# A change to a kernel

A Trainium2 kernel in raw Bass. Each change is traced through the code before it is run; then its result is given, and at the end why.

## The inputs

From the reference program:

~~~python
kernel_name = 'mk_prb_d1_jaxref_r4_1e4857'
~~~

The reference program's inputs, by name, type and shape:

~~~text
L0_attn_x: float32 [16, 512, 256]
L0_attn_Wk: float32 [256, 256]
L0_attn_bk: float32 [256]
L0_attn_Wq: float32 [256, 256]
L0_attn_bq: float32 [256]
L0_attn_Wv: float32 [256, 256]
L0_attn_bv: float32 [256]
L0_ffn_W_r: float32 [256, 256]
L0_ffn_W_k: float32 [256, 256]
L0_ffn_W_v: float32 [256, 256]
L0_ffn_mu_r: float32 [256]
L0_ffn_mu_k: float32 [256]
~~~

## The kernel

This version passes the check below. Lines that stand in the diff are not repeated here, as marked.

~~~python
from concourse import mybir
from contextlib import ExitStack
def attention_and_channel_mix_kernel(nc, x, Wk, bk, Wq, bq, Wv, bv, Wr, Wkf, Wvf, mu_r, mu_k, out):
    F32 = mybir.dt.float32
    F32R = mybir.dt.float32r
    ALU = mybir.AluOpType
    ACT = mybir.ActivationFunctionType
    AX = mybir.AxisListType
    B, S, D = x.shape
    P = 128
    NT = S // P
    NC = D // P
    EPS = 1e-5
# ... lines 14 to 20 stand in the diff
    PROB_TILES = ((3,), (2, 0), (1,))
# ... lines 22 to 35 stand in the diff
            return ctx.enter_context(nc.sbuf_tensor(name, shape, dt))
        def sem(name):
            return ctx.enter_context(nc.semaphore(name))
        x_all = sb("x_all", [P, B, NT, D])
        xn = sb("xn", [P, NT, D])
        xT = sb("xT", [P, NC, S + 2])
        x_hi, x_lo = sb("x_hi", [P, NC, S], F32R), sb("x_lo", [P, NC, S], F32R)
        x_first, t_first = sb("x_first", [P, NC, P]), sb("t_first", [P, NC, P])
        diff = sb("diff", [P, NC, S])
        mixk, mixr = sb("mixk", [P, NC, S]), sb("mixr", [P, NC, S])
# ... lines 46 to 86 stand in the diff
        b_loaded = {n: sem(f"b_loaded_{n}") for n in ("q", "k", "v")}
# ... lines 88 to 94 stand in the diff
        diff_ready = sem("diff_ready")
        mixk_ready, mixk_hi_ready, mixk_lo_ready = sem("mixk_ready"), sem("mixk_hi_ready"), sem("mixk_lo_ready")
        mixr_ready, mixr_hi_ready, mixr_lo_ready = sem("mixr_ready"), sem("mixr_hi_ready"), sem("mixr_lo_ready")
        t_ready, t_hi_ready, t_lo_ready = sem("t_ready"), sem("t_hi_ready"), sem("t_lo_ready")
        v_ready, v_hi_ready, v_lo_ready = sem("v_ready"), sem("v_hi_ready"), sem("v_lo_ready")
        masked = sem("masked")
# ... lines 101 to 117 stand in the diff
        W_SCALE = {"m": 1.0, "v": 1.0, "kf": 1.0, "r": 1.0, "vf": 0.5}
        def by_chunk(n):
            return psum[:, W_BANK[n], :].rearrange("p (c o) -> p c o", o=D)
        block = ctx.enter_context(nc.Block())
        x_v = x.rearrange("b (t p) d -> b p t d", p=P)
        out_v = out.rearrange("b (t p) d -> b p t d", p=P)
        @block.sync
        def _(sp):
            for h in range(2):
                sp.dma_start(x_all[:, 0, 2 * h:2 * h + 2, :], x_v[0, :, 2 * h:2 * h + 2, :]).then_inc(x0_loaded[h], 16)
            def load_w(n, w_in):
                sp.dma_start(raw[n][:, :, :], w_in.rearrange("(o p) c -> p o c", p=P)).then_inc(w_loaded[n], 16)
            load_w("kf", Wkf)
            load_w("v", Wv)
# ... lines 132 to 157 stand in the diff
            def three_passes(dst, parts):
                for n, ((s_hi, s_lo), (m_hi, m_lo)) in enumerate(parts):
                    nc.tensor.matmul(dst, s_hi, m_hi, start=(n == 0), stop=False)
                    nc.tensor.matmul(dst, s_hi, m_lo, start=False, stop=False)
                    last = nc.tensor.matmul(dst, s_lo, m_hi, start=False, stop=(n == len(parts) - 1))
# ... lines 163 to 192 stand in the diff
                    if i % 2 == 1:
                        last.then_inc(v_ready, 1)
            def transpose_w(n):
                for c in range(NC):
                    for o in range(NC):
                        last = nc.tensor.transpose(psum[:, W_BANK[n], c * D + o * P:c * D + (o + 1) * P],
                                                   raw[n][:, o, c * P:(c + 1) * P], ident[:, :])
                last.then_inc(w_ready, 1)
            pe.wait_ge(zeroed, 1)
            for _ in range(WARM_UP):
                nc.tensor.matmul(psum[:, 7, 0:2 * P], probs[:, 0:P], probs[:, 0:2 * P], start=True, stop=True)
            pe.wait_ge(consts_ready, 4)
            pe.wait_ge(w_loaded["kf"], 16)
            transpose_w("kf")
            pe.wait_ge(w_shifted["q"], 2)
            pe.wait_ge(w_shifted["k"], 2)
            for c in range(NC):
                for o in range(NC):
# ... lines 211 to 304 stand in the diff
                sc.dma_start(raw[n][:, :, :], w_in.rearrange("(o p) c -> p o c", p=P)).then_inc(w_loaded[n], 16)
            sc.preload_act_table(ACT.Exp)
            for n in ("q", "k", "v"):
                sc.wait_ge(w_loaded[n], 16)
                for o in range(NC):
                    nc.scalar.activation(scratch[n][:, o, :], raw[n][:, o, :], ACT.Copy,
                                         accum_out=row_total[:, QKV[n], o:o + 1]).then_inc(total_ready, 1)
            def whole_x(c):
                nc.scalar.activation(x_first[:, c, :], psum[:, XT_BANK[c], 0:P], ACT.Copy, bias=UNIT)
# ... lines 314 to 328 stand in the diff
                    sc.wait_ge(t_ready, 2 * b + d + 1)
                    nc.scalar.activation(t_first[:, d, :], psum[:, T_BANK[d], 0:P], ACT.Copy)
                    nc.scalar.activation(t_hi[:, d, :], psum[:, T_BANK[d], :], ACT.Copy).then_inc(t_hi_ready, 1)
# ... lines 332 to 339 stand in the diff
            def whole_w(n):
                nc.scalar.activation(raw[n][:, :, :], by_chunk(n), ACT.Copy, scale=W_SCALE[n]).then_inc(w_whole_ready, 1)
            upper_w("kf")
            whole_w("kf")
            upper_w("m")
            for c in range(NC):
                sc.wait_ge(xT_ready, c + 1)
                upper_x(c)
            for c in range(NC):
                sc.wait_ge(x_lo_ready, c + 1)
                whole_x(c)
            upper_w("v")
            upper_t(0)
            upper_w("r")
            whole_w("r")
            upper_w("vf")
            whole_w("vf")
# ... lines 357 to 423 stand in the diff
                last.then_inc(ready, 1)
            def lower_t(b, chunks=range(NC)):
                for d in chunks:
                    dv.wait_ge(t_hi_ready, 2 * b + d + 1)
                    nc.vector.tensor_tensor(t_lo[:, d, :], psum[:, T_BANK[d], :], f32(t_hi[:, d, :]),
                                            ALU.subtract).then_inc(t_lo_ready, 1)
# ... lines 430 to 437 stand in the diff
                                        ALU.subtract).then_inc(w_lo_ready, 1)
            def prepare(names, at):
                these = slice(QKV[names[0]], QKV[names[-1]] + 1)
                dv.wait_ge(total_ready, NC * (QKV[names[-1]] + 1))
                nc.vector.tensor_scalar(neg_mean_w[:, these, :], row_total[:, these, :], -1.0 / D, None, ALU.mult).then_inc(mean_ready, 1)
                for n in names:
                    dv.wait_ge(b_loaded[n], 16)
                dv.wait_ge(mean_ready, at)
                nc.vector.scalar_tensor_tensor(out=shift[:, these, :], in0=bias[:, these, :], scalar=UNIT,
                                               in1=neg_mean_w[:, these, :], op0=ALU.mult, op1=ALU.add).then_inc(shift_ready, 1)
                dv.wait_ge(shift_ready, at)
                for n in names:
# ... lines 450 to 540 stand in the diff
                gp.dma_start(bias[:, QKV[n], :], b_in.rearrange("(o p) -> p o", p=P),
                             allow_slow_non_contiguous=True).then_inc(b_loaded[n], 16)
            gp.memset(probs[:, 0:2 * P], 0.0).then_inc(zeroed, 1)
            gp.memset(neg_half[:, :], -0.5).then_inc(consts_ready, 1)
            gp.memset(xT[:, :, 0:1], 0.0).then_inc(consts_ready, 1)
            load_bias("q", bq)
            load_bias("k", bk)
            load_bias("v", bv)
            for tile in (ident, mask):
                gp.memset(tile[:, :], 0.0).then_inc(zeroed, 1)
            gp.wait_ge(zeroed, 3)
            gp.affine_select(out=ident[:, :], in_=ident[:, :], compare_op=ALU.not_equal, fill=1.0, base=0,
                             pattern=[[-1, P]], channel_multiplier=1).then_inc(consts_ready, 1)
            causal = mask[:, :].rearrange("p (a k) -> p a k", k=P)
            gp.affine_select(out=causal, in_=causal, compare_op=ALU.is_ge, fill=MASKED, base=0,
# ... lines 556 to 562 stand in the diff
            inverse_deviation(0)
            for n, m_in in (("k", mu_k), ("r", mu_r)):
                gp.dma_start(mu[n][:, :], m_in.rearrange("(c p) -> p c", p=P), allow_slow_non_contiguous=True).then_inc(mu_loaded, 16)
            def lower_w(n):
                gp.wait_ge(w_whole_ready, MIX_W_AT[n])
                nc.gpsimd.tensor_tensor(w_lo[n][:, :, :], raw[n][:, :, :], f32(w_hi[n][:, :, :]),
                                        ALU.subtract).then_inc(mix_w_lo_ready, 1)
            lower_w("kf")
            for c in range(NC):
# ... lines 572 to 609 stand in the diff
    import numpy as _np
    import concourse.bacc as _bacc
    from concourse import mybir as _mybir
    from concourse.bass_utils import run_bass_kernel_spmd as _run
    nc = _bacc.Bacc("TRN2", target_bir_lowering=False, num_devices=1)
    arrays, args = {}, []
    for name in _INS:
        a = _np.ascontiguousarray(inputs[name])
        arrays[f"in_{name}"] = a
        args.append(nc.dram_tensor(f"in_{name}", a.shape, _mybir.dt.from_np(a.dtype), kind="ExternalInput").ap())
    out = nc.dram_tensor("out_0", inputs["L0_attn_x"].shape, _mybir.dt.float32, kind="ExternalOutput").ap()
    attention_and_channel_mix_kernel(nc, *args, out)
    r = _run(nc, [arrays], core_ids=[0])
    return r.results[0]["out_0"]
~~~

## The check

Each version is built for the chip and then run in the instruction-level simulator with its race detector on. The run must end, and the outputs must be finite and agree with the reference within bounds. A version can fail by a data race, a semaphore race, a deadlock, NaN or inf, wrong values, a read of memory that it has not written, or a refusal by the build. The simulator fills memory that was never written with NaN and refuses most reads of bytes that still belong to an earlier tile.

## Change 1, to the kernel above

~~~diff
--- before.py
+++ after.py
@@ -14,7 +14,6 @@
     UNIT = float(D) ** -0.5
     MASKED = -1e30
     WARM_UP = 6
-    LOOP = (1, B - 2)
     PROB_AT = {3: 0, 2: 512, 0: 896, 1: 1024}
     PROB_COLS = 1280
     PROB_GROUPS = ((0, 512), (512, 1024), (1024, 1280))
@@ -22,14 +21,14 @@
     SCORES = {3: (0, 0), 2: (1, 0), 1: (2, 0), 0: (2, 256)}
     SCORE_ORDER = (3, 2, 1, 0)
     XT_BANK = (3, 4)
-    T_BANK = (5, 4)
     KEY_BANK = (5, 6)
     PROB_BANK = (7, 0, 1)
-    GATE_BANK = (2, 3)
-    ATTN_BANK = (4, 5)
-    FFN_BANK = (6, 7)
-    LAST_FFN_BANK = (6, 7, 0, 1)
-    V_BANK = (6, 7)
+    GATE_BANK = (2, 5)
+    T_BANK = (6, 3)
+    V_BANK = (4, 2)
+    FFN_BANK = (5, 7)
+    ATTN_BANK = (3, 6)
+    ATTN_ORDER = (3, 2, 1, 0)
     ctx = ExitStack()
     with ctx:
         def sb(name, shape, dt=F32):
@@ -46,41 +45,41 @@
         mixk_hi, mixk_lo = sb("mixk_hi", [P, NC, S], F32R), sb("mixk_lo", [P, NC, S], F32R)
         mixr_hi, mixr_lo = sb("mixr_hi", [P, NC, S], F32R), sb("mixr_lo", [P, NC, S], F32R)
         t_hi, t_lo = sb("t_hi", [P, NC, S], F32R), sb("t_lo", [P, NC, S], F32R)
-        v_hi, v_lo = sb("v_hi", [P, NT, D], F32R), sb("v_lo", [P, NT, D], F32R)
+        v_hi = [sb(f"v_hi{n}", [P, NT, D], F32R) for n in range(2)]
+        v_lo = [sb(f"v_lo{n}", [P, NT, D], F32R) for n in range(2)]
         probs = sb("probs", [P, PROB_COLS])
         pT_hi, pT_lo = sb("pT_hi", [P, PROB_COLS], F32R), sb("pT_lo", [P, PROB_COLS], F32R)
         relu = sb("relu", [P, NC, S])
         act = sb("act", [P, NC, S])
         act_hi, act_lo = sb("act_hi", [P, NC, S], F32R), sb("act_lo", [P, NC, S], F32R)
         gate = sb("gate", [P, NT, D])
-        attn = sb("attn", [P, NT, D])
-        ffn = sb("ffn", [P, NT, D])
-        y = sb("y", [P, NT, D])
         stats = sb("stats", [P, NT, 6])
         mv = sb("mv", [P, NT, 2])
         var_eps, rstd = sb("var_eps", [P, NT]), sb("rstd", [P, NT])
+        neg_mean, shift_x = sb("neg_mean", [P, NT]), sb("shift_x", [P, NT])
         neg_half = sb("neg_half", [P, NT])
         neg_max, row_sum, inv_sum = sb("neg_max", [P, NT]), sb("row_sum", [P, NT]), sb("inv_sum", [P, NT])
         ident = sb("ident", [P, P])
         mask = sb("mask", [P, 2 * P])
-        raw = {n: sb(f"raw_{n}", [P, NC, D]) for n in ("q", "k", "v")}
-        raw.update({"r": ffn[:, 0:2, :], "vf": ffn[:, 2:4, :], "kf": y[:, 0:2, :]})
+        raw = {n: sb(f"raw_{n}", [P, NC, D]) for n in ("q", "k", "v", "kf", "r", "vf")}
         QKV = {"q": 0, "k": 1, "v": 2}
         bias, shift = sb("bias", [P, 3, NC]), sb("shift", [P, 3, NC])
         row_total, neg_mean_w = sb("row_total", [P, 3, NC]), sb("neg_mean_w", [P, 3, NC])
         mu = {n: sb(f"mu_{n}", [P, NC]) for n in ("r", "k")}
-        scratch = {"q": gate[:, 0:2, :], "k": gate[:, 2:4, :], "v": attn[:, 0:2, :]}
+        scratch = {"q": gate[:, 0:2, :], "k": gate[:, 2:4, :], "v": relu[:, 0, :].rearrange("p (c o) -> p c o", o=D)}
         w_hi = {n: sb(f"w_hi_{n}", [P, NC, D], F32R) for n in ("m", "v", "kf", "r", "vf")}
         w_lo = {n: sb(f"w_lo_{n}", [P, NC, D], F32R) for n in ("m", "v", "kf", "r", "vf")}
         psum = ctx.enter_context(nc.psum_tensor("psum", [P, 8, 512], F32))
         def tile_of(banks, i):
             return psum[:, banks[i // 2], (i % 2) * D:(i % 2 + 1) * D]
+        def by_tile(bank):
+            return psum[:, bank, :].rearrange("p (t d) -> p t d", d=D)
         def score_tile(i, cols):
             bank, at = SCORES[i]
             return psum[:, bank, at:at + cols]
         def f32(ap):
             return ap.bitcast(F32)
-        x_loaded = sem("x_loaded")
+        x_loaded = [sem(f"x_loaded_{b}") for b in range(B)]
         x0_loaded = [sem(f"x0_loaded_{h}") for h in range(2)]
         y_stored = sem("y_stored")
         w_loaded = {n: sem(f"w_loaded_{n}") for n in ("q", "k", "v", "kf", "r", "vf")}
@@ -88,7 +87,7 @@
         mu_loaded = sem("mu_loaded")
         zeroed, consts_ready = sem("zeroed"), sem("consts_ready")
         stats_ready, mv_ready = sem("stats_ready"), sem("mv_ready")
-        var_ready, rstd_ready = sem("var_ready"), sem("rstd_ready")
+        var_ready, rstd_ready, shift_x_ready = sem("var_ready"), sem("rstd_ready"), sem("shift_x_ready")
         xn_ready = sem("xn_ready")
         xT_ready = sem("xT_ready")
         xT_copied, x_hi_ready, x_lo_ready = sem("xT_copied"), sem("x_hi_ready"), sem("x_lo_ready")
@@ -101,17 +100,17 @@
         scores_ready, max_ready, exp_ready = sem("scores_ready"), sem("max_ready"), sem("exp_ready")
         pT_ready, pT_hi_ready, pT_lo_ready = sem("pT_ready"), sem("pT_hi_ready"), sem("pT_lo_ready")
         inv_ready = sem("inv_ready")
-        attn_ready, attn_added = sem("attn_ready"), sem("attn_added")
+        attn_ready = sem("attn_ready")
         key_ready, relu_ready = sem("key_ready"), sem("relu_ready")
         act_ready, act_hi_ready, act_lo_ready = sem("act_ready"), sem("act_hi_ready"), sem("act_lo_ready")
         gate_ready, tanh_ready = sem("gate_ready"), sem("tanh_ready")
-        ffn_ready, ffn_gated = sem("ffn_ready"), sem("ffn_gated")
+        ffn_ready, ffn_gated, ffn_added = sem("ffn_ready"), sem("ffn_gated"), sem("ffn_added")
         y_ready = sem("y_ready")
         total_ready, mean_ready, shift_ready = sem("total_ready"), sem("mean_ready"), sem("shift_ready")
         w_shifted = {n: sem(f"w_shifted_{n}") for n in ("q", "k", "v")}
         w_ready, w_hi_ready, w_lo_ready = sem("w_ready"), sem("w_hi_ready"), sem("w_lo_ready")
         w_whole_ready, mix_w_lo_ready = sem("w_whole_ready"), sem("mix_w_lo_ready")
-        W_BANK = {"kf": 0, "m": 5, "v": 6, "r": 1, "vf": 2}
+        W_BANK = {"kf": 0, "m": 5, "v": 2, "r": 1, "vf": 7}
         W_AT = {n: i + 1 for i, n in enumerate(W_BANK)}
         ATTN_W_AT = {"m": 1, "v": 2}
         MIX_W_AT = {"kf": 1, "r": 2, "vf": 3}
@@ -132,26 +131,19 @@
             load_w("r", Wr)
             load_w("vf", Wvf)
             def load(b):
-                sp.dma_start(x_all[:, b, :, :], x_v[b]).then_inc(x_loaded, 16)
-            def load_ahead(b):
-                sp.wait_ge(x_loaded, 16 * b + 32)
-                load(b + 3)
-            def store(b):
-                sp.wait_ge(y_ready, 2 * b + 2)
-                sp.dma_start(out_v[b], y[:, :, :]).then_inc(y_stored, 16)
+                sp.dma_start(x_all[:, b, :, :], x_v[b]).then_inc(x_loaded[b], 16)
             load(1)
-            sp.wait_ge(x_loaded, 16)
+            sp.wait_ge(x_loaded[1], 16)
             load(2)
-            load_ahead(0)
-            store(0)
-            with sp.Fori(LOOP[0], B - 3) as b:
-                load_ahead(b)
-                store(b)
-            for b in (B - 3, B - 2):
-                store(b)
-            for t in range(NT):
-                sp.wait_ge(y_ready, 2 * (B - 1) + t + 1)
-                sp.dma_start(out_v[B - 1, :, t, :], y[:, t, :]).then_inc(y_stored, 16)
+            sp.wait_ge(x_loaded[2], 16)
+            for b in range(B - 1):
+                if b + 3 < B:
+                    load(b + 3)
+                sp.wait_ge(y_ready, 4 * b + 4)
+                sp.dma_start(out_v[b], x_all[:, b, :, :]).then_inc(y_stored, 16)
+            for n, i in enumerate(ATTN_ORDER):
+                sp.wait_ge(y_ready, 4 * (B - 1) + n + 1)
+                sp.dma_start(out_v[B - 1, :, i, :], x_all[:, B - 1, i, :]).then_inc(y_stored, 16)
             sp.wait_ge(y_stored, 16 * (B - 1 + NT))
         @block.tensor
         def _(pe):
@@ -163,30 +155,31 @@
                 return last
             def halves(hi, lo, c, cols):
                 return hi[:, c, cols], lo[:, c, cols]
-            def transpose_x(b, first=False):
+            def transpose_x(b):
                 pe.wait_ge(xn_ready, 4 * b + 4)
-                if not first:
-                    pe.wait_ge(tanh_ready, 2 * b - 2)
+                if b > 0:
+                    pe.wait_ge(y_ready, 4 * b - 4)
+                    pe.wait_ge(v_lo_ready, 2 * b - 1)
                 for c in range(NC):
                     for i in range(NT):
                         last = nc.tensor.transpose(psum[:, XT_BANK[c], i * P:(i + 1) * P],
                                                    xn[:, i, c * P:(c + 1) * P], ident[:, :])
                     last.then_inc(xT_ready, 1)
-            def project_t(b, first=False):
+            def project_t(b):
                 pe.wait_ge(x_hi_ready, 2 * b + 2)
                 pe.wait_ge(x_lo_ready, 2 * b + 2)
+                if b == 0:
+                    pe.wait_ge(xT_copied, NC)
+                else:
+                    pe.wait_ge(relu_ready, 2 * b)
                 for d in range(NC):
-                    if not first:
-                        pe.wait_ge(attn_added, 4 * b - 2 + 2 * d)
-                    elif d == 1:
-                        pe.wait_ge(xT_copied, NC)
                     three_passes(psum[:, T_BANK[d], :], [
                         (halves(w_hi["m"], w_lo["m"], c, slice(d * P, (d + 1) * P)), halves(x_hi, x_lo, c, slice(0, S)))
                         for c in range(NC)]).then_inc(t_ready, 1)
-            def project_v(b, first=False):
+            def project_v(b):
                 for i in range(NT):
-                    if i % 2 == 0 and not first:
-                        pe.wait_ge(ffn_gated, 2 * b - 1 + i // 2)
+                    if i == 2 and b > 0:
+                        pe.wait_ge(tanh_ready, 2 * b - 1)
                     last = three_passes(tile_of(V_BANK, i), [
                         (halves(x_hi, x_lo, c, slice(i * P, (i + 1) * P)), halves(w_hi["v"], w_lo["v"], c, slice(0, D)))
                         for c in range(NC)])
@@ -211,94 +204,99 @@
                     last = nc.tensor.matmul(psum[:, W_BANK["m"], c * D:(c + 1) * D], raw["k"][:, o, c * P:(c + 1) * P],
                                             raw["q"][:, o, :], start=(o == 0), stop=(o == NC - 1))
             last.then_inc(w_ready, 1)
-            transpose_x(0, first=True)
+            transpose_x(0)
             pe.wait_ge(w_shifted["v"], 2)
             transpose_w("v")
             for n in ("r", "vf"):
                 pe.wait_ge(w_loaded[n], 16)
                 transpose_w(n)
             pe.wait_ge(w_lo_ready, ATTN_W_AT["m"])
-            project_t(0, first=True)
+            project_t(0)
             pe.wait_ge(w_lo_ready, ATTN_W_AT["v"])
-            project_v(0, first=True)
-            def turn(b, following, first=False):
+            project_v(0)
+            def scores(b):
                 pe.wait_ge(t_lo_ready, 2 * b + 2)
                 for i in SCORE_ORDER:
-                    if first and i > 0:
+                    if b == 0 and i > 1:
                         pe.wait_ge(w_whole_ready, 4 - i)
                     if i == 1:
-                        pe.wait_ge(tanh_ready, 2 * b)
+                        pe.wait_ge(v_lo_ready, 2 * b + 2)
                     if i > 0:
-                        last = three_passes(score_tile(i, (i + 1) * P), [
+                        three_passes(score_tile(i, (i + 1) * P), [
                             (halves(x_hi, x_lo, c, slice(i * P, (i + 1) * P)), halves(t_hi, t_lo, c, slice(0, (i + 1) * P)))
-                            for c in range(NC)])
+                            for c in range(NC)]).then_inc(scores_ready, 1)
                     else:
                         for c in range(NC):
                             last = nc.tensor.matmul(score_tile(0, P), x_first[:, c, :], t_first[:, c, :],
                                                     start=(c == 0), stop=(c == NC - 1))
-                    if i != 1:
                         last.then_inc(scores_ready, 1)
-                if following:
-                    transpose_x(b + 1)
-                if first:
+            def keys(b):
+                if b == 0:
                     pe.wait_ge(mix_w_lo_ready, MIX_W_AT["kf"])
+                else:
+                    pe.wait_ge(ffn_gated, 2 * b)
+                    pe.wait_ge(y_ready, 4 * b)
                 pe.wait_ge(mixk_lo_ready, b + 1)
-                pe.wait_ge(v_lo_ready, 2 * b + 1)
                 for o in range(NC):
                     three_passes(psum[:, KEY_BANK[o], :], [
                         (halves(w_hi["kf"], w_lo["kf"], c, slice(o * P, (o + 1) * P)), halves(mixk_hi, mixk_lo, c, slice(0, S)))
                         for c in range(NC)]).then_inc(key_ready, 1)
-                pe.wait_ge(v_lo_ready, 2 * b + 2)
+            def transpose_probs(b):
+                if b == 0:
+                    pe.wait_ge(w_whole_ready, MIX_W_AT["vf"])
+                pe.wait_ge(exp_ready, 4 * b + 4)
                 for g, tiles in enumerate(PROB_TILES):
-                    if g == 0:
-                        pe.wait_ge(exp_ready, 4 * b + 1)
-                    if g == 1:
-                        pe.wait_ge(exp_ready, 4 * b + 4)
                     for i in tiles:
                         for j in range(i + 1):
                             at = PROB_AT[i] + j * P
                             last = nc.tensor.transpose(psum[:, PROB_BANK[g], at % 512:at % 512 + P],
                                                        probs[:, at:at + P], ident[:, :])
                     last.then_inc(pT_ready, 1)
-                if first:
+            def gates(b):
+                if b == 0:
                     pe.wait_ge(mix_w_lo_ready, MIX_W_AT["r"])
                 pe.wait_ge(mixr_lo_ready, b + 1)
                 for i in range(NT):
-                    if following and i == 2:
-                        pe.wait_ge(x_hi_ready, 2 * b + 3)
+                    if i == 2:
+                        pe.wait_ge(relu_ready, 2 * b + 1)
                     last = three_passes(tile_of(GATE_BANK, i), [
                         (halves(mixr_hi, mixr_lo, c, slice(i * P, (i + 1) * P)), halves(w_hi["r"], w_lo["r"], c, slice(0, D)))
                         for c in range(NC)])
                     if i % 2 == 1:
                         last.then_inc(gate_ready, 1)
-                if following:
-                    pe.wait_ge(x_hi_ready, 2 * b + 4)
-                pe.wait_ge(relu_ready, 2 * b + 2)
-                for n, i in enumerate((3, 2, 0, 1)):
-                    if i > 0:
-                        pe.wait_ge(pT_lo_ready, 3 * b + (3, 2, 1)[i - 1])
-                    last = three_passes(tile_of(ATTN_BANK, i), [
-                        ((pT_hi[:, PROB_AT[i] + j * P:PROB_AT[i] + (j + 1) * P], pT_lo[:, PROB_AT[i] + j * P:PROB_AT[i] + (j + 1) * P]),
-                         (v_hi[:, j, :], v_lo[:, j, :])) for j in range(i + 1)])
-                    if n % 2 == 1:
-                        last.then_inc(attn_ready, 1)
-                if first:
+            def channel_mix(b):
+                if b == 0:
                     pe.wait_ge(mix_w_lo_ready, MIX_W_AT["vf"])
                 pe.wait_ge(act_lo_ready, 2 * b + 2)
+                pe.wait_ge(tanh_ready, 2 * b + 2)
                 for i in range(NT):
-                    last = three_passes(tile_of(FFN_BANK, i) if following else psum[:, LAST_FFN_BANK[i], 0:D], [
+                    if i == 2:
+                        pe.wait_ge(pT_lo_ready, 3 * b + 1)
+                    last = three_passes(tile_of(FFN_BANK, i), [
                         (halves(act_hi, act_lo, c, slice(i * P, (i + 1) * P)), halves(w_hi["vf"], w_lo["vf"], c, slice(0, D)))
                         for c in range(NC)])
-                    if i % 2 == 1 or not following:
+                    if i % 2 == 1:
                         last.then_inc(ffn_ready, 1)
+            def attention(b):
+                pe.wait_ge(pT_lo_ready, 3 * b + 3)
+                pe.wait_ge(t_lo_ready, min(2 * b + 4, 2 * B))
+                for i in ATTN_ORDER:
+                    three_passes(tile_of(ATTN_BANK, i), [
+                        ((pT_hi[:, PROB_AT[i] + j * P:PROB_AT[i] + (j + 1) * P], pT_lo[:, PROB_AT[i] + j * P:PROB_AT[i] + (j + 1) * P]),
+                         (v_hi[b % 2][:, j, :], v_lo[b % 2][:, j, :])) for j in range(i + 1)]).then_inc(attn_ready, 1)
+            for b in range(B):
+                following = b + 1 < B
+                scores(b)
+                if following:
+                    transpose_x(b + 1)
+                keys(b)
+                transpose_probs(b)
+                gates(b)
                 if following:
                     project_t(b + 1)
                     project_v(b + 1)
-            turn(0, True, first=True)
-            with pe.Fori(*LOOP) as b:
-                turn(b, True)
-            turn(B - 2, True)
-            turn(B - 1, False)
+                channel_mix(b)
+                attention(b)
         @block.scalar
         def _(sc):
             for n, w_in in (("q", Wq), ("k", Wk)):
@@ -314,15 +312,21 @@
                 nc.scalar.activation(xT[:, c, 1:S + 1], psum[:, XT_BANK[c], :], ACT.Copy).then_inc(xT_copied, 1)
             def upper_x(c):
                 nc.scalar.activation(x_hi[:, c, :], psum[:, XT_BANK[c], :], ACT.Copy, bias=UNIT).then_inc(x_hi_ready, 1)
-            def copy_x(b):
+            def copy_x(b, c):
+                sc.wait_ge(xT_ready, 2 * b + c + 1)
                 sc.wait_ge(mixr_ready, b)
-                for c in range(NC):
-                    sc.wait_ge(xT_ready, 2 * b + c + 1)
-                    whole_x(c)
-                    upper_x(c)
-            def upper_mix(b, src, dst, src_ready, dst_ready, read):
+                whole_x(c)
+                upper_x(c)
+            def normalise(b):
+                sc.wait_ge(shift_x_ready, b + 1)
+                sc.wait_ge(xT_ready, 2 * b)
+                for t in range(NT):
+                    nc.scalar.activation(xn[:, t, :], x_all[:, b, t, :], ACT.Identity, bias=shift_x[:, t:t + 1],
+                                         scale=rstd[:, t:t + 1]).then_inc(xn_ready, 1)
+            def upper_mix(b, src, dst, src_ready, dst_ready, taken):
                 sc.wait_ge(src_ready, b + 1)
-                sc.wait_ge(read, 2 * b)
+                if b > 0:
+                    sc.wait_ge(taken, 2 * b)
                 nc.scalar.activation(dst[:, :, :], src[:, :, :], ACT.Copy).then_inc(dst_ready, 1)
             def upper_t(b):
                 for d in range(NC):
@@ -332,8 +336,7 @@
             def upper_v(b):
                 for h in range(2):
                     sc.wait_ge(v_ready, 2 * b + h + 1)
-                    nc.scalar.activation(v_hi[:, 2 * h:2 * h + 2, :], psum[:, V_BANK[h], :].rearrange("p (t d) -> p t d", d=D),
-                                         ACT.Copy).then_inc(v_hi_ready, 1)
+                    nc.scalar.activation(v_hi[b % 2][:, 2 * h:2 * h + 2, :], by_tile(V_BANK[h]), ACT.Copy).then_inc(v_hi_ready, 1)
             def upper_w(n):
                 sc.wait_ge(w_ready, W_AT[n])
                 nc.scalar.activation(w_hi[n][:, :, :], by_chunk(n), ACT.Copy, scale=W_SCALE[n]).then_inc(w_hi_ready, 1)
@@ -357,67 +360,70 @@
             upper_v(0)
             upper_mix(0, mixk, mixk_hi, mixk_ready, mixk_hi_ready, key_ready)
             upper_mix(0, mixr, mixr_hi, mixr_ready, mixr_hi_ready, gate_ready)
-            def turn(b, following):
+            normalise(1)
+            def exps(b):
                 for n, i in enumerate(SCORE_ORDER):
-                    sc.wait_ge(max_ready, 3 * b + min(n, 2) + 1)
+                    sc.wait_ge(max_ready, 4 * b + n + 1)
                     nc.scalar.activation(probs[:, PROB_AT[i]:PROB_AT[i] + (i + 1) * P], score_tile(i, (i + 1) * P), ACT.Exp,
                                          bias=neg_max[:, i:i + 1], accum_out=row_sum[:, i:i + 1]).then_inc(exp_ready, 1)
-                if following:
-                    copy_x(b + 1)
-                sc.wait_ge(act_ready, 2 * b)
+            def rectify(b, o):
+                sc.wait_ge(key_ready, 2 * b + o + 1)
+                if b > 0:
+                    sc.wait_ge(act_ready, 2 * b - 1 + o)
+                nc.scalar.activation(relu[:, o, :], psum[:, KEY_BANK[o], :], ACT.Relu).then_inc(relu_ready, 1)
+            for b in range(B):
+                following = b + 1 < B
+                exps(b)
                 for o in range(NC):
-                    sc.wait_ge(key_ready, 2 * b + o + 1)
-                    nc.scalar.activation(relu[:, o, :], psum[:, KEY_BANK[o], :], ACT.Relu).then_inc(relu_ready, 1)
+                    rectify(b, o)
+                    if following:
+                        copy_x(b + 1, o)
                 for g, (lo, hi) in enumerate(PROB_GROUPS):
                     sc.wait_ge(pT_ready, 3 * b + g + 1)
                     nc.scalar.activation(pT_hi[:, lo:hi], psum[:, PROB_BANK[g], 0:hi - lo], ACT.Copy).then_inc(pT_hi_ready, 1)
                 for o in range(NC):
-                    sc.wait_ge(act_ready, 2 * b + o + 1)
-                    nc.scalar.activation(act_hi[:, o, :], act[:, o, :], ACT.Copy).then_inc(act_hi_ready, 1)
-                sc.wait_ge(ffn_gated, 2 * b)
+                    sc.wait_ge(relu_ready, 2 * b + o + 1)
+                    nc.scalar.activation(act_hi[:, o, :], relu[:, o, :], ACT.Square).then_inc(act_hi_ready, 1)
+                if b > 0:
+                    sc.wait_ge(ffn_added, 2 * b)
                 for h in range(2):
                     sc.wait_ge(gate_ready, 2 * b + h + 1)
-                    nc.scalar.activation(gate[:, 2 * h:2 * h + 2, :], psum[:, GATE_BANK[h], :].rearrange("p (t d) -> p t d", d=D),
-                                         ACT.Tanh, scale=0.5).then_inc(tanh_ready, 1)
+                    nc.scalar.activation(gate[:, 2 * h:2 * h + 2, :], by_tile(GATE_BANK[h]), ACT.Tanh, scale=0.5).then_inc(tanh_ready, 1)
                 if following:
+                    upper_t(b + 1)
+                    upper_v(b + 1)
                     upper_mix(b + 1, mixk, mixk_hi, mixk_ready, mixk_hi_ready, key_ready)
                     upper_mix(b + 1, mixr, mixr_hi, mixr_ready, mixr_hi_ready, gate_ready)
-                    upper_t(b + 1)
-                    upper_v(b + 1)
-            turn(0, True)
-            with sc.Fori(*LOOP) as b:
-                turn(b, True)
-            turn(B - 2, True)
-            turn(B - 1, False)
+                if b + 2 < B:
+                    normalise(b + 2)
         @block.vector
         def _(dv):
-            def statistics(b, loaded):
+            def statistics(b):
                 for t in range(NT):
-                    loaded(t)
+                    if b == 0:
+                        dv.wait_ge(x0_loaded[t // 2], 16)
+                    elif t == 0:
+                        dv.wait_ge(x_loaded[b], 16)
                     nc.vector.bn_stats(stats[:, t, :], x_all[:, b, t, :]).then_inc(stats_ready, 1)
-            def aggregate(b):
+                dv.wait_ge(stats_ready, 4 * b + 4)
+                if b > 0:
+                    dv.wait_ge(shift_x_ready, b)
                 for t in range(NT):
                     nc.vector.bn_aggr(mv[:, t, :], stats[:, t, :]).then_inc(mv_ready, 1)
                 dv.wait_ge(mv_ready, 4 * b + 4)
+                nc.vector.tensor_scalar(neg_mean[:, :], mv[:, :, 0], -1.0, None, ALU.mult)
                 nc.vector.tensor_scalar(var_eps[:, :], mv[:, :, 1], EPS, None, ALU.add).then_inc(var_ready, 1)
-            def normalise(b, tiles=range(NT)):
-                if 0 in tiles:
-                    dv.wait_ge(rstd_ready, b + 1)
-                    dv.wait_ge(xT_ready, 2 * b)
-                for t in tiles:
-                    nc.vector.tensor_scalar(xn[:, t, :], x_all[:, b, t, :], mv[:, t, 0:1], rstd[:, t:t + 1],
-                                            ALU.subtract, ALU.mult).then_inc(xn_ready, 1)
             def difference(b):
                 dv.wait_ge(xT_copied, 2 * b + 2)
                 nc.vector.tensor_tensor(diff[:, :, :], xT[:, :, 1:S + 1], xT[:, :, 0:S], ALU.subtract).then_inc(diff_ready, 1)
-            def lower_x(b, whole):
-                for c in range(NC):
-                    dv.wait_ge(x_hi_ready, 2 * b + c + 1)
-                    nc.vector.scalar_tensor_tensor(out=x_lo[:, c, :], in0=whole(c), scalar=UNIT, in1=f32(x_hi[:, c, :]),
-                                                   op0=ALU.add, op1=ALU.subtract).then_inc(x_lo_ready, 1)
+            def lower_x(b, c, whole):
+                dv.wait_ge(x_hi_ready, 2 * b + c + 1)
+                nc.vector.scalar_tensor_tensor(out=x_lo[:, c, :], in0=whole, scalar=UNIT, in1=f32(x_hi[:, c, :]),
+                                               op0=ALU.add, op1=ALU.subtract).then_inc(x_lo_ready, 1)
             def mix(b, m, dst, ready, lo_ready):
                 dv.wait_ge(diff_ready, b + 1)
-                dv.wait_ge(lo_ready, b)
+                if b > 0:
+                    dv.wait_ge(lo_ready, b)
                 for c in range(NC):
                     last = nc.vector.scalar_tensor_tensor(out=dst[:, c, :], in0=diff[:, c, :], scalar=mu[m][:, c:c + 1],
                                                           in1=xT[:, c, 0:S], op0=ALU.mult, op1=ALU.add)
@@ -430,8 +436,8 @@
             def lower_v(b):
                 for h in range(2):
                     dv.wait_ge(v_hi_ready, 2 * b + h + 1)
-                    nc.vector.tensor_tensor(v_lo[:, 2 * h:2 * h + 2, :], psum[:, V_BANK[h], :].rearrange("p (t d) -> p t d", d=D),
-                                            f32(v_hi[:, 2 * h:2 * h + 2, :]), ALU.subtract).then_inc(v_lo_ready, 1)
+                    nc.vector.tensor_tensor(v_lo[b % 2][:, 2 * h:2 * h + 2, :], by_tile(V_BANK[h]),
+                                            f32(v_hi[b % 2][:, 2 * h:2 * h + 2, :]), ALU.subtract).then_inc(v_lo_ready, 1)
             def lower_w(n):
                 dv.wait_ge(w_hi_ready, W_AT[n])
                 nc.vector.tensor_tensor(w_lo[n][:, :, :], by_chunk(n), f32(w_hi[n][:, :, :]),
@@ -450,91 +456,68 @@
                     for o in range(NC):
                         nc.vector.tensor_scalar(raw[n][:, o, :], raw[n][:, o, :], shift[:, QKV[n], o:o + 1],
                                                 UNIT if n == "q" else 1.0, ALU.add, ALU.mult).then_inc(w_shifted[n], 1)
-            statistics(0, lambda t: dv.wait_ge(x0_loaded[t // 2], 16))
-            dv.wait_ge(stats_ready, 4)
-            aggregate(0)
+            statistics(0)
             prepare(("q", "k"), 1)
-            normalise(0)
+            dv.wait_ge(rstd_ready, 1)
+            for t in range(NT):
+                nc.vector.tensor_scalar(xn[:, t, :], x_all[:, 0, t, :], mv[:, t, 0:1], rstd[:, t:t + 1],
+                                        ALU.subtract, ALU.mult).then_inc(xn_ready, 1)
             dv.wait_ge(consts_ready, 4)
             prepare(("v",), 2)
             lower_w("m")
-            lower_x(0, lambda c: psum[:, XT_BANK[c], :])
-            statistics(1, lambda t: dv.wait_ge(x_loaded, 16))
+            for c in range(NC):
+                lower_x(0, c, psum[:, XT_BANK[c], :])
+            statistics(1)
             lower_w("v")
-            dv.wait_ge(stats_ready, 8)
-            aggregate(1)
             lower_t(0, (0,))
             dv.wait_ge(mu_loaded, 32)
             mix(0, "k", mixk, mixk_ready, mixk_lo_ready)
             lower_t(0, (1,))
             mix(0, "r", mixr, mixr_ready, mixr_lo_ready)
-            normalise(1)
             lower_v(0)
-            def turn(b, following, after_next):
+            def maxima(b):
                 for n, i in enumerate(SCORE_ORDER):
-                    if i > 0:
-                        dv.wait_ge(scores_ready, 3 * b + n + 1)
-                        bank, at = SCORES[i]
-                        diagonal = psum[:, bank, at + i * P:at + (i + (1 if i > 1 else 2)) * P]
-                        nc.vector.tensor_tensor(diagonal, diagonal, mask[:, 0:P if i > 1 else 2 * P], ALU.add).then_inc(masked, 1)
-                        dv.wait_ge(masked, 3 * b + n + 1)
-                    last = nc.vector.tensor_reduce(neg_max[:, i:i + 1], score_tile(i, (i + 1) * P), AX.X, ALU.max,
-                                                   negate=True)
-                    if i != 1:
-                        last.then_inc(max_ready, 1)
-                if after_next:
-                    statistics(b + 2, lambda t: dv.wait_ge(x_loaded, 16 * b + 32) if t == 0 else None)
-                    dv.wait_ge(stats_ready, 4 * b + 12)
+                    dv.wait_ge(scores_ready, 4 * b + n + 1)
+                    bank, at = SCORES[i]
+                    diagonal = psum[:, bank, at + i * P:at + (i + 1) * P]
+                    nc.vector.tensor_tensor(diagonal, diagonal, mask[:, 0:P], ALU.add).then_inc(masked, 1)
+                    dv.wait_ge(masked, 4 * b + n + 1)
+                    nc.vector.tensor_reduce(neg_max[:, i:i + 1], score_tile(i, (i + 1) * P), AX.X, ALU.max,
+                                            negate=True).then_inc(max_ready, 1)
+            def weigh(b):
+                dv.wait_ge(ffn_added, 2 * b + 2)
+                for n, i in enumerate(ATTN_ORDER):
+                    dv.wait_ge(attn_ready, 4 * b + n + 1)
+                    nc.vector.scalar_tensor_tensor(out=x_all[:, b, i, :], in0=tile_of(ATTN_BANK, i), scalar=inv_sum[:, i:i + 1],
+                                                   in1=x_all[:, b, i, :], op0=ALU.mult, op1=ALU.add).then_inc(y_ready, 1)
+            for b in range(B):
+                following = b + 1 < B
+                maxima(b)
+                if b + 2 < B:
+                    statistics(b + 2)
                 dv.wait_ge(exp_ready, 4 * b + 4)
                 nc.vector.reciprocal(inv_sum[:, :], row_sum[:, :]).then_inc(inv_ready, 1)
-                if after_next:
-                    aggregate(b + 2)
                 if following:
+                    for c in range(NC):
+                        lower_x(b + 1, c, xT[:, c, 1:S + 1])
                     difference(b + 1)
-                if after_next:
-                    normalise(b + 2, (0, 1))
                 for g, (lo, hi) in enumerate(PROB_GROUPS):
                     dv.wait_ge(pT_hi_ready, 3 * b + g + 1)
                     nc.vector.tensor_tensor(pT_lo[:, lo:hi], psum[:, PROB_BANK[g], 0:hi - lo], f32(pT_hi[:, lo:hi]),
                                             ALU.subtract).then_inc(pT_lo_ready, 1)
-                if after_next:
-                    normalise(b + 2, (2, 3))
                 if following:
-                    lower_x(b + 1, lambda c: xT[:, c, 1:S + 1])
                     mix(b + 1, "k", mixk, mixk_ready, mixk_lo_ready)
                     mix(b + 1, "r", mixr, mixr_ready, mixr_lo_ready)
-                dv.wait_ge(inv_ready, b + 1)
-                dv.wait_ge(y_ready, 2 * b)
-                for n, i in enumerate((3, 2, 0, 1)):
-                    dv.wait_ge(attn_ready, 2 * b + n // 2 + 1)
-                    nc.vector.scalar_tensor_tensor(out=attn[:, i, :], in0=tile_of(ATTN_BANK, i), scalar=inv_sum[:, i:i + 1],
-                                                   in1=x_all[:, b, i, :], op0=ALU.mult, op1=ALU.add).then_inc(attn_added, 1)
-                dv.wait_ge(tanh_ready, 2 * b + 2)
-                if following:
-                    for h in range(2):
-                        two = slice(2 * h, 2 * h + 2)
-                        dv.wait_ge(ffn_ready, 2 * b + h + 1)
-                        nc.vector.scalar_tensor_tensor(out=ffn[:, two, :], in0=gate[:, two, :], scalar=1.0,
-                                                       in1=psum[:, FFN_BANK[h], :].rearrange("p (t d) -> p t d", d=D),
-                                                       op0=ALU.add, op1=ALU.mult).then_inc(ffn_gated, 1)
-                else:
-                    dv.wait_ge(attn_added, 4 * b + 4)
-                    dv.wait_ge(y_stored, 16 * b)
-                    for i in range(NT):
-                        dv.wait_ge(ffn_ready, 2 * b + i + 1)
-                        nc.vector.scalar_tensor_tensor(out=ffn[:, i, :], in0=gate[:, i, :], scalar=1.0,
-                                                       in1=psum[:, LAST_FFN_BANK[i], 0:D],
-                                                       op0=ALU.add, op1=ALU.mult).then_inc(ffn_gated, 1)
-                        dv.wait_ge(ffn_gated, 2 * b + i + 1)
-                        nc.vector.tensor_tensor(y[:, i, :], attn[:, i, :], ffn[:, i, :], ALU.add).then_inc(y_ready, 1)
-                if following:
                     lower_t(b + 1)
                     lower_v(b + 1)
-            turn(0, True, True)
-            with dv.Fori(*LOOP) as b:
-                turn(b, True, True)
-            turn(B - 2, True, False)
-            turn(B - 1, False, False)
+                for h in range(2):
+                    two = slice(2 * h, 2 * h + 2)
+                    dv.wait_ge(tanh_ready, 2 * b + h + 1)
+                    dv.wait_ge(ffn_ready, 2 * b + h + 1)
+                    nc.vector.scalar_tensor_tensor(out=gate[:, two, :], in0=gate[:, two, :], scalar=1.0, in1=by_tile(FFN_BANK[h]),
+                                                   op0=ALU.add, op1=ALU.mult).then_inc(ffn_gated, 1)
+                dv.wait_ge(inv_ready, b + 1)
+                weigh(b)
         @block.gpsimd
         def _(gp):
             def load_bias(n, b_in):
@@ -556,7 +539,11 @@
                              pattern=[[0, 2], [-1, P]], channel_multiplier=1).then_inc(consts_ready, 1)
             def inverse_deviation(b):
                 gp.wait_ge(var_ready, b + 1)
+                if b > 1:
+                    gp.wait_ge(xn_ready, 4 * b)
                 nc.gpsimd.tensor_tensor(rstd[:, :], var_eps[:, :], neg_half[:, :], ALU.pow).then_inc(rstd_ready, 1)
+                gp.wait_ge(rstd_ready, b + 1)
+                nc.gpsimd.tensor_tensor(shift_x[:, :], neg_mean[:, :], rstd[:, :], ALU.mult).then_inc(shift_x_ready, 1)
             def lower(b, whole, hi, lo, hi_ready, lo_ready):
                 gp.wait_ge(hi_ready, b + 1)
                 nc.gpsimd.tensor_tensor(lo[:, :, :], whole[:, :, :], f32(hi[:, :, :]), ALU.subtract).then_inc(lo_ready, 1)
@@ -572,38 +559,32 @@
                 gp.wait_ge(xT_copied, c + 1)
                 last = nc.gpsimd.tensor_tensor(diff[:, c, :], xT[:, c, 1:S + 1], xT[:, c, 0:S], ALU.subtract)
             last.then_inc(diff_ready, 1)
+            gp.wait_ge(xn_ready, 4)
             inverse_deviation(1)
             lower_w("r")
             lower(0, mixk, mixk_hi, mixk_lo, mixk_hi_ready, mixk_lo_ready)
             lower_w("vf")
             lower(0, mixr, mixr_hi, mixr_lo, mixr_hi_ready, mixr_lo_ready)
-            def turn(b, following, after_next):
-                if after_next:
+            for b in range(B):
+                if b + 2 < B:
                     inverse_deviation(b + 2)
                 for o in range(NC):
                     gp.wait_ge(relu_ready, 2 * b + o + 1)
-                    if o == 0:
-                        gp.wait_ge(act_hi_ready, 2 * b)
-                        gp.wait_ge(act_lo_ready, 2 * b)
+                    if b > 0:
+                        gp.wait_ge(act_lo_ready, 2 * b - 1 + o)
                     nc.gpsimd.tensor_tensor(act[:, o, :], relu[:, o, :], relu[:, o, :], ALU.mult).then_inc(act_ready, 1)
                 for o in range(NC):
+                    gp.wait_ge(act_ready, 2 * b + o + 1)
                     gp.wait_ge(act_hi_ready, 2 * b + o + 1)
                     nc.gpsimd.tensor_tensor(act_lo[:, o, :], act[:, o, :], f32(act_hi[:, o, :]),
                                             ALU.subtract).then_inc(act_lo_ready, 1)
-                if following:
+                if b + 1 < B:
                     lower(b + 1, mixk, mixk_hi, mixk_lo, mixk_hi_ready, mixk_lo_ready)
                     lower(b + 1, mixr, mixr_hi, mixr_lo, mixr_hi_ready, mixr_lo_ready)
-                    gp.wait_ge(attn_added, 4 * b + 4)
-                    gp.wait_ge(y_stored, 16 * b)
-                    for h in range(2):
-                        two = slice(2 * h, 2 * h + 2)
-                        gp.wait_ge(ffn_gated, 2 * b + h + 1)
-                        nc.gpsimd.tensor_tensor(y[:, two, :], attn[:, two, :], ffn[:, two, :], ALU.add).then_inc(y_ready, 1)
-            turn(0, True, True)
-            with gp.Fori(*LOOP) as b:
-                turn(b, True, True)
-            turn(B - 2, True, False)
-            turn(B - 1, False, False)
+                for h in range(2):
+                    two = slice(2 * h, 2 * h + 2)
+                    gp.wait_ge(ffn_gated, 2 * b + h + 1)
+                    nc.gpsimd.tensor_tensor(x_all[:, b, two, :], x_all[:, b, two, :], gate[:, two, :], ALU.add).then_inc(ffn_added, 1)
 _INS = ["L0_attn_x", "L0_attn_Wk", "L0_attn_bk", "L0_attn_Wq", "L0_attn_bq", "L0_attn_Wv", "L0_attn_bv",
         "L0_ffn_W_r", "L0_ffn_W_k", "L0_ffn_W_v", "L0_ffn_mu_r", "L0_ffn_mu_k"]
 def kernel(**inputs):
~~~

### Trace

1. Hunks in order.
 - Bank constants: `LOOP` and `LAST_FFN_BANK` go. T is (6,3), V (4,2), GATE (2,5), FFN (5,7), ATTN (3,6). `SCORES` stays, with tiles 1 and 0 both in bank 2.
 - Buffers: `v_hi`/`v_lo` are doubled; `attn`, `ffn`, `y` go; `raw` gets six own buffers; `neg_mean`, `shift_x` are new; "v" scratch lies in `relu`.
 - Semaphores: `x_loaded` per batch, `shift_x_ready`, `ffn_added`; `attn_added` goes.
 - `W_BANK`: v to 2, vf to 7.
 - Sync: static loop, stores from `x_all`.
 - PE: split into functions, new waits, `scores_ready` once per score tile, `attn_ready` once per attention tile.
 - ScalarE: `normalise`, Square, `exps` with `4 * b + n + 1`.
 - VectorE: per-tile masks and maxima, gating into `gate`, result into `x_all`.
 - GpSimd: `shift_x`, guards, residual add into `x_all`.

2. Space and operands. `attn`, `ffn` and `y` free 12 KiB per partition. The three extra raw buffers take 6 KiB and the second V pair 8 KiB, so growth is about 2 KiB. `neg_mean` and `shift_x` add bytes only. GpSimd touches SBUF only. Each VectorE op has at most one PSUM tensor, except `diagonal`, which is one PSUM input plus the SBUF mask. The "v" scratch view is 512 columns as (2,256). Its ScalarE write is ordered before `rectify(0,0)` by semaphores: VectorE waits `total_ready` 6 before it raises `w_shifted["v"]`, PE waits for that before `keys(0)`, and `rectify(0,0)` waits `key_ready` 1. This closes.

3. Normalisation, b=1. Does `shift_x` exist before its read? VectorE writes `neg_mean`, then `var_eps` with var_ready 2. GpSimd waits `xn_ready` 4 and var_ready 2, writes `rstd` (rstd_ready 2), waits 2, writes `shift_x` (shift_x_ready 2). ScalarE waits 2, and xT_ready 2 frees `xn`. For b=2, `gp.wait_ge(xn_ready, 8)` protects `rstd` and `shift_x` from the readers of batch 1, and `dv.wait_ge(shift_x_ready, 2)` protects `neg_mean` and `mv`. Last b=B-1 follows the same form. Initialised and ordered.

4. Could the first turn deadlock? PE scores(0) needs t_lo 2, w_whole 1 and 2, v_lo 2, all produced in prologues. transpose_x(1) needs xn_ready 8, from ScalarE `normalise(1)` before `exps(0)`. keys(0) gives key_ready 1, 2, so relu_ready reaches 2. exp_ready 4 releases probability transposes. `project_t(1)` needs x_hi and x_lo 4, which `copy_x(1, o)` and `lower_x(1, c)` give without later PE work. ScalarE then passes tanh before `upper_t(1)`, and PE project_v(1) at i=2 needs tanh_ready 1. channel_mix(0) needs act_lo 2 and tanh 2. attention(0) needs t_lo 4, given by VectorE before its wait on ffn_ready. weigh(0) waits ffn_added 2, from GpSimd after its `lower(1,...)` calls. A middle b has the same chain, and at b=B-1 `min(2*b+4, 2*B)` caps at the attained value. No cycle appears.

5. Bank reuse between turns. T bank 6 was key bank 1: relu_ready 2b covers it. T bank 3 was XT: x_hi_ready covers its last read. V bank 4 was XT 1 as well. V bank 2 was gate bank 0, covered by tanh_ready 2b-1. Gate bank 5 was key bank 0, covered by relu_ready 2b+1. FFN 5 was gate, tanh_ready 2b+2; FFN 7 was PROB group 0, pT_lo_ready 3b+1. ATTN 3 and 6 were T, covered by t_lo_ready. Handovers of whole banks are closed.

6. What about sharing inside one bank? Bank 2 holds score tile 1 at columns 0–255 and tile 0 at 256–383. The old text had `if i != 1: last.then_inc(scores_ready, 1)`, so VectorE reached bank 2 only after both tiles. Now tile 1 does `for c in range(NC)]).then_inc(scores_ready, 1)` and PE goes straight to `nc.tensor.matmul(score_tile(0, P), ...)`. At b=0 the count is 3 after tile 1 and VectorE at n=2 waits `4*0+2+1 = 3`, then reads and writes `diagonal` at bank 2 columns 128–255. PE writes bank 2 columns 256–383 with no wait between. All 128 partitions are used, so every quadrant overlaps. The Trainium skill's "PSUM — Partial Sum Buffer" page says that different addresses in one bank and quadrant still collide between two engines, and that guarding must be by bank. Do other waits order the pair? PE waits v_lo_ready before tile 1 and nothing before tile 0. VectorE waits only `scores_ready` and `masked`. The pair is unordered.

7. The same bank has a second pair. VectorE increments max_ready to 3 after tile 1. ScalarE's n=2 wait is `max_ready, 3`, and its Exp reads bank 2. VectorE goes on to n=3, waits scores_ready 4, then masks and reduces tile 0 in bank 2. No wait on exp_ready lies between. The old `min(n, 2) + 1`, with the increment withheld for i=1, made ScalarE wait for both. With b=1 the values are 7 and 8, with b=B-1 `4B-1` and `4B`, and the relation is identical.

8. Attention. `ATTN_ORDER` is (3,2,1,0) and tiles 3, 2 lie in bank 6. After tile 3 attn_ready is 1. `weigh(0)` may read bank 6 once it holds 1, while PE writes tile 2 into bank 6. VectorE first waits ffn_added 2, which may or may not delay it past PE; nothing requires it. The same holds for tiles 1 and 0 in bank 3. The replaced code incremented only at `n % 2 == 1`.

9. Residual data. Gating writes `gate` after tanh 2b+h+1, GpSimd reads it after ffn_gated, and the next tanh waits ffn_added 2b. `x_all` is read by weigh after ffn_added 2b+2 and stored after y_ready 4b+4, or for the last batch tile by tile after y_ready 4b+n+1. `tanh` of 0.5x plus 1, times half-scaled Wvf, remains the gate formula. Square on ScalarE feeding `act_hi` and the product on GpSimd feeding `act_lo` agree up to rounding. Values hold.

10. Weighing. Deadlock, space, uninitialised reads and values closed. The unordered accesses to bank 2 occur in the first turn: PE write beside VectorE read/write, then ScalarE read beside VectorE. They touch disjoint bytes, so the forecast rests on conflicts being judged per bank; the skill says the hardware raises an error for them. The expected first failure is a PSUM bank conflict on bank 2, with banks 6 and 3 as later, similar cases.

Verdict before the run: it fails with a data race (chance of passing: 15 in 100).

### Result

The version failed with a data race.

~~~text
PsumBankConflict: PSUM bank conflict (core 0): DVE READ(psum) and the earlier PE WRITE(psum) both use PSUM bank 2, partitions 0-31, and nothing orders them: the earlier instruction is PE instruction #90 and engine DVE is only synchronized with PE instructions through #88.
Prior Instruction I-223 :  PE Matmult out=[dt.float32@psum_set+1280:[[4096, 128], [1, 128]]] in=[dt.float32@t_first_set+128:[[256, 128], [1, 128]], dt.float32@x_first_set+128:[[256, 128], [1, 128]]] start_tensor_calc=False stop_tensor_calc=True tile_size=(128, 128) tile_position=(0, 0)  update:S[scores_ready]++1
Current Instruction I-4178 : DVE TensorTensor wait:S[scores_ready]>=3 out=[dt.float32@psum_set+1152:[[4096, 128], [1, 128]]] in=[dt.float32@psum_set+1152:[[4096, 128], [1, 128]], dt.float32@mask_set:[[256, 128], [1, 128]]] op=AluOpType.add  update:S[masked]++1
~~~

## Trying a fix

Step 6 found this: PE #90 writes tile 0 at bank 2, while `scores_ready` 3 covers PE only through #88. Steps 7 and 8 name the same slip at `max_ready` and `attn_ready`. Each consumer's wait must cover both tiles of a shared bank.

~~~diff
--- before.py
+++ after.py
@@ -364,5 +364,5 @@
             def exps(b):
                 for n, i in enumerate(SCORE_ORDER):
-                    sc.wait_ge(max_ready, 4 * b + n + 1)
+                    sc.wait_ge(max_ready, 4 * b + (1, 2, 4, 4)[n])
                     nc.scalar.activation(probs[:, PROB_AT[i]:PROB_AT[i] + (i + 1) * P], score_tile(i, (i + 1) * P), ACT.Exp,
                                          bias=neg_max[:, i:i + 1], accum_out=row_sum[:, i:i + 1]).then_inc(exp_ready, 1)
@@ -478,5 +478,5 @@
             def maxima(b):
                 for n, i in enumerate(SCORE_ORDER):
-                    dv.wait_ge(scores_ready, 4 * b + n + 1)
+                    dv.wait_ge(scores_ready, 4 * b + (1, 2, 4, 4)[n])
                     bank, at = SCORES[i]
                     diagonal = psum[:, bank, at + i * P:at + (i + 1) * P]
@@ -488,5 +488,5 @@
                 dv.wait_ge(ffn_added, 2 * b + 2)
                 for n, i in enumerate(ATTN_ORDER):
-                    dv.wait_ge(attn_ready, 4 * b + n + 1)
+                    dv.wait_ge(attn_ready, 4 * b + (2, 2, 4, 4)[n])
                     nc.vector.scalar_tensor_tensor(out=x_all[:, b, i, :], in0=tile_of(ATTN_BANK, i), scalar=inv_sum[:, i:i + 1],
                                                    in1=x_all[:, b, i, :], op0=ALU.mult, op1=ALU.add).then_inc(y_ready, 1)
~~~

VectorE enters bank 2 after both score matmul groups, ScalarE after both maxima, and `weigh` enters bank 6 or 3 after both its attention tiles. Increment totals stay four per turn, and PE needs nothing from the consumer between paired tiles, so no cycle arises. Space is unchanged. The remaining risk is a second fault in the rewritten schedule that this early conflict hid; the other bank handovers appear covered, so a pass is likely. Chance of passing: 86 in 100.

The patched version passed the check.

The pass confirms the three longer waits together; no run tested one alone, and the patched version was not run on a chip. The patch cures the fault by real orderings. It gives up only the consumers' overlap with the second tile of a pair in banks 2, 6 and 3. The cause's "must cover both tiles" is too strong: a separate bank for each tile would also do, if one is free at that point.

## Why change 1 failed

Two engines must be ordered per PSUM bank and quadrant, even where their bytes are disjoint. The rule stands on the PSUM skill page and in the message. That page reports an error and wrong data when such accesses overlap in time, so a chip is exposed too (not run). Before the change, `if i != 1:` withheld the signals until tile 0 was done, and `min(n, 2) + 1` held ScalarE back.

The trace in hindsight. Step 6 decided it.

Step 5 is false where it says "T bank 3 was XT: x_hi_ready covers its last read". For b=0 the last reader is `whole_x`, and the line that closes it is `pe.wait_ge(xT_copied, NC)`. The same correction applies to the sentence after it on V bank 4, which `whole_x(1)` also reads last at b=0.

Step 5 is also false for the last turn where it says "ATTN 3 and 6 were T, covered by t_lo_ready". At b=B-1 no `project_t(b + 1)` runs, so bank 6 was last key bank 1. Its reader is the Relu of `rectify(b, 1)`, and `pe.wait_ge(act_lo_ready, 2 * b + 2)` in `channel_mix` covers it, because GpSimd waits for that Relu before it makes `act` and then `act_lo`. The handover is still closed.

The pairs of steps 7 and 8 follow from the code but are not named by the message. The patched version orders both of them, and its pass does not show that the check would have reported either.

To carry over. When a semaphore increment per bank is split into one per tile, check whether two tiles share a PSUM bank. Where they also share a quadrant, the consumer of the first must then also be ordered with the producer of the second, if the two are different engines, even at disjoint columns.
